# Ring-slot wait for the fp32 count tiles in the non-dense path, and the softmax denominator handling in the attention layers' normalisation

A Trainium2 kernel in raw Bass, reviewed for correctness before it was run.

## The reference

~~~python
import numpy as np
import jax
import jax.numpy as jnp
def _softmax(x, axis=-1):
    return jax.nn.softmax(x, axis=axis)
def _gelu(x):
    return jax.nn.gelu(x, approximate=True)
def _silu(x):
    return jax.nn.silu(x)
def _sigmoid(x):
    return jax.nn.sigmoid(x)
def _layernorm(x, axis=-1, eps=1e-05):
    m = jnp.mean(x, axis=axis, keepdims=True)
    v = jnp.var(x, axis=axis, keepdims=True)
    return (x - m) / jnp.sqrt(v + eps)
def _scatter_add(tgt, idx, src, axis=0):
    return tgt.at[idx].add(src)
def _segment_sum(src, seg, n):
    return jax.ops.segment_sum(src, seg, n)
kernel_name = 'mk_gnn_preln_d4_gnn_r16_358d30'
def setup_inputs(seed: int=0):
    np.random.seed(seed)
    _w = jnp.asarray
    def _rec_inputs():
        import jax
        import jax.numpy as jnp
        _gk = jax.random.key(seed)
        x = -0.0005121 + 1.001 * jax.random.normal(jax.random.fold_in(_gk, 1), (3125, 64), jnp.float32)
        src = jax.random.randint(jax.random.fold_in(_gk, 2), (100000,), 0, 3125, jnp.int32)
        dst = jax.random.randint(jax.random.fold_in(_gk, 3), (100000,), 0, 3125, jnp.int32)
        _o = jnp.argsort(dst, stable=True)
        src = src[_o]
        dst = dst[_o]
        edge_attr_64 = -8.16379e-05 + 0.999858 * jax.random.normal(jax.random.fold_in(_gk, 12), (100000, 64), jnp.float32)
        return (x, src, dst, edge_attr_64)
    x, src, dst, edge_attr_64 = _rec_inputs()
    def _L0_gnn_setup():
        import jax, jax.numpy as jnp
        import numpy as np
        N_NODES = 3125
        N_EDGES = 37500
        D = 64
        H = 4
        L = 4
        NEG_SLOPE = 0.2
        def _gat_layer(h, src_e, dst_e, W, al, ar, b):
            fs = (h @ W).reshape(N_NODES, H, D)
            el = jnp.einsum('nhd,hd->nh', fs, al)
            er = jnp.einsum('nhd,hd->nh', fs, ar)
            e = jax.nn.leaky_relu(el[src_e] + er[dst_e], NEG_SLOPE)
            m = jax.ops.segment_max(e, dst_e, num_segments=N_NODES)
            m = jax.lax.stop_gradient(m)
            ex = jnp.exp(e - m[dst_e])
            denom = jax.ops.segment_sum(ex, dst_e, num_segments=N_NODES)
            alpha = ex / denom[dst_e]
            msg = alpha[:, :, None] * fs[src_e]
            rst = jax.ops.segment_sum(msg, dst_e, num_segments=N_NODES)
            rst = rst + b.reshape(1, H, D)
            return rst.sum(axis=1)
        key = jax.random.key(seed)
        ks = jax.random.split(key, 9)
        feat = jax.random.normal(ks[0], (N_NODES, D), dtype=jnp.float32)
        src = jax.random.randint(ks[1], (N_EDGES,), 0, N_NODES, dtype=jnp.int32)
        dst = jax.random.randint(ks[2], (N_EDGES,), 0, N_NODES, dtype=jnp.int32)
        Ws = jax.random.normal(ks[3], (L, D, H * D), dtype=jnp.float32) / np.sqrt(D)
        attn_l = jax.random.normal(ks[4], (L, H, D), dtype=jnp.float32) / np.sqrt(D)
        attn_r = jax.random.normal(ks[5], (L, H, D), dtype=jnp.float32) / np.sqrt(D)
        gat_bias = jax.random.normal(ks[6], (L, H * D), dtype=jnp.float32) * 0.02
        h_bias = jax.random.normal(ks[7], (D,), dtype=jnp.float32) * 0.02
        return {'feat': feat, 'src': src, 'dst': dst, 'Ws': Ws, 'attn_l': attn_l, 'attn_r': attn_r, 'gat_bias': gat_bias, 'h_bias': h_bias}
    _L0_gnn_all = _L0_gnn_setup()
    _L0_gnn_in = {k: v for k, v in _L0_gnn_all.items() if k in ('Ws', 'attn_l', 'attn_r', 'gat_bias', 'h_bias')}
    del _L0_gnn_all
    def _L1_gnn_setup():
        import jax, jax.numpy as jnp
        import numpy as np
        N, D = (6250, 64)
        E, DE = (100000, 64)
        MSG_H, MSG_OUT = (128, 64)
        NODE_H = 128
        LN_EPS = 1e-05
        key = jax.random.key(seed)
        ks = jax.random.split(key, 10)
        def glorot(k, shape):
            fan_in = shape[0]
            return jax.random.normal(k, shape, jnp.float32) / jnp.sqrt(jnp.float32(fan_in))
        return {'nodes': jax.random.normal(ks[0], (N, D), jnp.float32), 'edges': jax.random.normal(ks[1], (E, DE), jnp.float32), 'senders': jax.random.randint(ks[2], (E,), 0, N, jnp.int32), 'receivers': jax.random.randint(ks[3], (E,), 0, N, jnp.int32), 'msg_W1': glorot(ks[4], (2 * D + DE, MSG_H)), 'msg_b1': jnp.zeros((MSG_H,), jnp.float32), 'msg_W2': glorot(ks[5], (MSG_H, MSG_OUT)), 'msg_b2': jnp.zeros((MSG_OUT,), jnp.float32), 'node_W1': glorot(ks[6], (D + MSG_OUT, NODE_H)), 'node_b1': jnp.zeros((NODE_H,), jnp.float32), 'node_W2': glorot(ks[7], (NODE_H, D)), 'node_b2': jnp.zeros((D,), jnp.float32), 'ln_scale': jnp.ones((D,), jnp.float32), 'ln_offset': jnp.zeros((D,), jnp.float32)}
    _L1_gnn_all = _L1_gnn_setup()
    _L1_gnn_in = {k: v for k, v in _L1_gnn_all.items() if k in ('msg_W1', 'msg_b1', 'msg_W2', 'msg_b2', 'node_W1', 'node_b1', 'node_W2', 'node_b2', 'ln_scale', 'ln_offset')}
    del _L1_gnn_all
    def _L2_gnn_setup():
        import jax, jax.numpy as jnp
        import numpy as np
        N_NODES = 6250
        N_EDGES = 75000
        H = 64
        L = 3
        BN_EPS = 1e-05
        key = jax.random.key(seed)
        ks = jax.random.split(key, 6)
        scale = 1.0 / np.sqrt(H)
        x = jax.random.normal(ks[0], (N_NODES, H), jnp.float32)
        edge_index = jax.random.randint(ks[1], (2, N_EDGES), 0, N_NODES)
        Wl = jax.random.normal(ks[2], (L, H, H), jnp.float32) * scale
        Wr = jax.random.normal(ks[3], (L, H, H), jnp.float32) * scale
        b = jnp.zeros((L, H), jnp.float32)
        gamma = jnp.ones((L, H), jnp.float32)
        beta = jnp.zeros((L, H), jnp.float32)
        Wp = jax.random.normal(ks[4], (H, L * H), jnp.float32) * (1.0 / np.sqrt(L * H))
        bp = jnp.zeros((H,), jnp.float32)
        return {'x': x, 'edge_index': edge_index, 'Wl': Wl, 'Wr': Wr, 'b': b, 'gamma': gamma, 'beta': beta, 'Wp': Wp, 'bp': bp}
    _L2_gnn_all = _L2_gnn_setup()
    _L2_gnn_in = {k: v for k, v in _L2_gnn_all.items() if k in ('Wl', 'Wr', 'b', 'gamma', 'beta', 'Wp', 'bp')}
    del _L2_gnn_all
    def _L3_gnn_setup():
        import jax, jax.numpy as jnp
        import numpy as np
        N_NODES = 6250
        N_EDGES = 100000
        D_IN = 64
        D_OUT = 64
        key = jax.random.key(seed)
        k1, k2, k3, k4 = jax.random.split(key, 4)
        x = jax.random.normal(k1, (N_NODES, D_IN), dtype=jnp.float32)
        W = jax.random.normal(k2, (D_OUT, D_IN), dtype=jnp.float32) * 0.1
        b = jax.random.normal(k3, (D_OUT,), dtype=jnp.float32) * 0.1
        edge_index = jax.random.randint(k4, (2, N_EDGES), 0, N_NODES, dtype=jnp.int64 if jax.config.jax_enable_x64 else jnp.int32)
        return {'x': x, 'W': W, 'b': b, 'edge_index': edge_index}
    _L3_gnn_all = _L3_gnn_setup()
    _L3_gnn_in = {k: v for k, v in _L3_gnn_all.items() if k in ('W', 'b')}
    del _L3_gnn_all
    return {'x': x, 'src': src, 'dst': dst, 'edge_attr_64': edge_attr_64, 'L0_gnn_Ws': _L0_gnn_in['Ws'], 'L0_gnn_attn_l': _L0_gnn_in['attn_l'], 'L0_gnn_attn_r': _L0_gnn_in['attn_r'], 'L0_gnn_gat_bias': _L0_gnn_in['gat_bias'], 'L0_gnn_h_bias': _L0_gnn_in['h_bias'], 'L1_gnn_msg_W1': _L1_gnn_in['msg_W1'], 'L1_gnn_msg_b1': _L1_gnn_in['msg_b1'], 'L1_gnn_msg_W2': _L1_gnn_in['msg_W2'], 'L1_gnn_msg_b2': _L1_gnn_in['msg_b2'], 'L1_gnn_node_W1': _L1_gnn_in['node_W1'], 'L1_gnn_node_b1': _L1_gnn_in['node_b1'], 'L1_gnn_node_W2': _L1_gnn_in['node_W2'], 'L1_gnn_node_b2': _L1_gnn_in['node_b2'], 'L1_gnn_ln_scale': _L1_gnn_in['ln_scale'], 'L1_gnn_ln_offset': _L1_gnn_in['ln_offset'], 'L2_gnn_Wl': _L2_gnn_in['Wl'], 'L2_gnn_Wr': _L2_gnn_in['Wr'], 'L2_gnn_b': _L2_gnn_in['b'], 'L2_gnn_gamma': _L2_gnn_in['gamma'], 'L2_gnn_beta': _L2_gnn_in['beta'], 'L2_gnn_Wp': _L2_gnn_in['Wp'], 'L2_gnn_bp': _L2_gnn_in['bp'], 'L3_gnn_W': _L3_gnn_in['W'], 'L3_gnn_b': _L3_gnn_in['b']}
def reference(x, src, dst, edge_attr_64, L0_gnn_Ws, L0_gnn_attn_l, L0_gnn_attn_r, L0_gnn_gat_bias, L0_gnn_h_bias, L1_gnn_msg_W1, L1_gnn_msg_b1, L1_gnn_msg_W2, L1_gnn_msg_b2, L1_gnn_node_W1, L1_gnn_node_b1, L1_gnn_node_W2, L1_gnn_node_b2, L1_gnn_ln_scale, L1_gnn_ln_offset, L2_gnn_Wl, L2_gnn_Wr, L2_gnn_b, L2_gnn_gamma, L2_gnn_beta, L2_gnn_Wp, L2_gnn_bp, L3_gnn_W, L3_gnn_b):
    import jax
    import jax.numpy as jnp
    def _L0_gnn_ref(feat, src, dst, Ws, attn_l, attn_r, gat_bias, h_bias):
        import jax, jax.numpy as jnp
        import numpy as np
        N_NODES = 3125
        N_EDGES = 37500
        D = 64
        H = 4
        L = 4
        NEG_SLOPE = 0.2
        def _gat_layer(h, src_e, dst_e, W, al, ar, b):
            fs = (h @ W).reshape(N_NODES, H, D)
            el = jnp.einsum('nhd,hd->nh', fs, al)
            er = jnp.einsum('nhd,hd->nh', fs, ar)
            e = jax.nn.leaky_relu(el[src_e] + er[dst_e], NEG_SLOPE)
            m = jax.ops.segment_max(e, dst_e, num_segments=N_NODES)
            m = jax.lax.stop_gradient(m)
            ex = jnp.exp(e - m[dst_e])
            denom = jax.ops.segment_sum(ex, dst_e, num_segments=N_NODES)
            alpha = ex / denom[dst_e]
            msg = alpha[:, :, None] * fs[src_e]
            rst = jax.ops.segment_sum(msg, dst_e, num_segments=N_NODES)
            rst = rst + b.reshape(1, H, D)
            return rst.sum(axis=1)
        loops = jnp.arange(N_NODES, dtype=src.dtype)
        src_e = jnp.concatenate([src, loops])
        dst_e = jnp.concatenate([dst, loops])
        h = feat
        for i in range(L):
            h = _gat_layer(h, src_e, dst_e, Ws[i], attn_l[i], attn_r[i], gat_bias[i])
        return h + h_bias
    def _L1_gnn_ref(nodes, edges, senders, receivers, msg_W1, msg_b1, msg_W2, msg_b2, node_W1, node_b1, node_W2, node_b2, ln_scale, ln_offset):
        import jax, jax.numpy as jnp
        import numpy as np
        N, D = (6250, 64)
        E, DE = (100000, 64)
        MSG_H, MSG_OUT = (128, 64)
        NODE_H = 128
        LN_EPS = 1e-05
        x = jnp.concatenate([nodes[senders], nodes[receivers], edges], axis=-1)
        h = jax.nn.relu(x @ msg_W1 + msg_b1)
        messages = jax.nn.relu(h @ msg_W2 + msg_b2)
        agg = jax.ops.segment_sum(messages, receivers, num_segments=nodes.shape[0])
        y = jnp.concatenate([nodes, agg], axis=-1)
        y = jax.nn.relu(y @ node_W1 + node_b1)
        y = y @ node_W2 + node_b2
        mean = jnp.mean(y, axis=-1, keepdims=True)
        var = jnp.var(y, axis=-1, keepdims=True)
        y = (y - mean) * jax.lax.rsqrt(var + LN_EPS) * ln_scale + ln_offset
        return nodes + y
    def _L2_gnn_ref(x, edge_index, Wl, Wr, b, gamma, beta, Wp, bp):
        import jax, jax.numpy as jnp
        import numpy as np
        N_NODES = 6250
        N_EDGES = 75000
        H = 64
        L = 3
        BN_EPS = 1e-05
        src, dst = (edge_index[0], edge_index[1])
        n = x.shape[0]
        deg = jax.ops.segment_sum(jnp.ones((src.shape[0],), x.dtype), dst, num_segments=n)
        inv_deg = (1.0 / jnp.maximum(deg, 1.0))[:, None]
        h = x
        layer_outputs = []
        for i in range(L):
            agg = jax.ops.segment_sum(h[src], dst, num_segments=n) * inv_deg
            h = agg @ Wl[i].T + b[i] + h @ Wr[i].T
            mu = h.mean(axis=0)
            var = h.var(axis=0)
            h = gamma[i] * (h - mu) * jax.lax.rsqrt(var + BN_EPS) + beta[i]
            h = jax.nn.relu(h)
            layer_outputs.append(h)
        h_cat = jnp.concatenate(layer_outputs, axis=-1)
        return h_cat @ Wp.T + bp
    def _L3_gnn_ref(x, W, b, edge_index):
        import jax, jax.numpy as jnp
        import numpy as np
        N_NODES = 6250
        N_EDGES = 100000
        D_IN = 64
        D_OUT = 64
        N = x.shape[0]
        loop = jnp.arange(N, dtype=edge_index.dtype)
        src = jnp.concatenate([edge_index[0], loop])
        dst = jnp.concatenate([edge_index[1], loop])
        E = src.shape[0]
        h = x @ W.T + b
        ones = jnp.ones((E,), dtype=h.dtype)
        deg = jax.ops.segment_sum(ones, src, num_segments=N)
        deg_inv_sqrt = jnp.where(deg > 0, jax.lax.rsqrt(jnp.maximum(deg, 1.0)), 0.0)
        norm = deg_inv_sqrt[src] * deg_inv_sqrt[dst]
        msg = norm[:, None] * h[src]
        agg_sum = jax.ops.segment_sum(msg, dst, num_segments=N)
        cnt = jax.ops.segment_sum(ones, dst, num_segments=N)
        out = agg_sum / jnp.maximum(cnt, 1.0)[:, None]
        return out
    edge_index = jnp.stack([src, dst])
    h = jnp.maximum(_layernorm(x, axis=-1), 0.0)
    x = x + _L0_gnn_ref(h, src, dst, L0_gnn_Ws, L0_gnn_attn_l, L0_gnn_attn_r, L0_gnn_gat_bias, L0_gnn_h_bias)
    h = jnp.maximum(_layernorm(x, axis=-1), 0.0)
    x = x + _L1_gnn_ref(h, edge_attr_64, src, dst, L1_gnn_msg_W1, L1_gnn_msg_b1, L1_gnn_msg_W2, L1_gnn_msg_b2, L1_gnn_node_W1, L1_gnn_node_b1, L1_gnn_node_W2, L1_gnn_node_b2, L1_gnn_ln_scale, L1_gnn_ln_offset)
    h = jnp.maximum(_layernorm(x, axis=-1), 0.0)
    x = x + _L2_gnn_ref(h, edge_index, L2_gnn_Wl, L2_gnn_Wr, L2_gnn_b, L2_gnn_gamma, L2_gnn_beta, L2_gnn_Wp, L2_gnn_bp)
    h = jnp.maximum(_layernorm(x, axis=-1), 0.0)
    x = x + _L3_gnn_ref(h, L3_gnn_W, L3_gnn_b, edge_index)
    return x
_drawn_inputs = setup_inputs
def setup_inputs(seed=0):
    import zlib
    import numpy as np
    out = dict(_drawn_inputs(seed))
    spreads = {'L1_gnn_msg_b1': (0.0, 0.275),
     'L1_gnn_msg_b2': (0.0, 0.1),
     'L1_gnn_node_b1': (0.0, 2.0),
     'L1_gnn_node_b2': (0.0, 0.8),
     'L1_gnn_ln_scale': (1.0, 0.2),
     'L1_gnn_ln_offset': (0.0, 0.46),
     'L2_gnn_b': (0.0, 2.0),
     'L2_gnn_gamma': (1.0, 0.534),
     'L2_gnn_beta': (0.0, 0.504),
     'L2_gnn_bp': (0.0, 0.449)}
    factors = {'L0_gnn_attn_r': 49.952, 'L0_gnn_h_bias': 8.0, 'L3_gnn_W': 8.0, 'L3_gnn_b': 64.0}
    for name, (base, spread) in spreads.items():
        noise = np.random.default_rng([zlib.crc32(name.encode()), seed]).standard_normal(out[name].shape)
        drawn = base * np.exp(spread * noise) if base else spread * noise
        out[name] = jnp.asarray(drawn.astype(out[name].dtype))
    for name, factor in factors.items():
        out[name] = (out[name] * factor).astype(out[name].dtype)
    return out
~~~

## The kernel before

This version passed the check below.

Parts that the change does not touch are left out, as marked.

~~~python
from contextlib import ExitStack
import numpy as np
import concourse.bass as bass
from concourse import mybir
from concourse.alu_op_type import AluOpType as ALU
f32 = mybir.dt.float32
bf16 = mybir.dt.bfloat16
f16 = mybir.dt.float16
i32 = mybir.dt.int32
ACT = mybir.ActivationFunctionType
AX = mybir.AxisListType
N, E, D = 3125, 100000, 64
P = 128
T = (N + P - 1) // P
NP = T * P
TAIL = N - (T - 1) * P
HEADS, L0, L2, HID = 4, 4, 3, 128
DA = D + 1
BANK = 512
EXACT = 2048
BIG = 1.0e30
CT = 7
NCC = CT * P
NCH = (E + P - 1) // P
FULL = E // P
LASTE = E - FULL * P
PADD = 1 << 15
WN = 8
NW = NP // WN
WPT = P // WN
KEYS = T * WN
RNG = 1024
OHR = 4
GW = [BANK] * (N // BANK) + [N % BANK]
NGR = len(GW)
BAND = 64.0
RC, PB = 7, 2
NBLKS = NGR * T
W_AT, E_AT, TR_AT, SC_AT = (2, 5, 8, 11), (4, 9, 14, 19), 16, 19
NORM_AT, MIN_AT = tuple(a + 3 for a in W_AT), tuple(a + 3 for a in E_AT)
GE = 4 * P
NGE = (NCH + 3) // 4
ZR = 4
RING = 5
PASSES = L2 + 1
def tiles_of(gi):
    return range(4 * gi, min(4 * gi + 4, T))
def build(nc, x_in, src_in, dst_in, attr_in, W0, al0, ar0, gb0, hb0, mW1, mb1, mW2, mb2, nW1, nb1,
          nW2, nb2, lnS, lnO, Wl2, Wr2, b2_, gam2, bet2, Wp2, bp2, W3, b3, out):
    ctx = ExitStack()
    with ctx:
        def sb(name, shape, dt=f32):
            return ctx.enter_context(nc.sbuf_tensor(name, shape, dt))
        def sem(name):
            return ctx.enter_context(nc.semaphore(name))
        def dram(name, shape, dt=f32):
            return nc.dram_tensor(name, shape, dt, kind="Internal").ap()
# ... lines 58 to 104 left out
        WX = sb("WX", [DA, L0, HEADS, DA])
        WL = sb("WL", [D, L0 + 1, 2 * HEADS])
# ... lines 107 to 109 left out
        AW = 37900
# ... lines 111 to 128 left out
        KT = share("build", P, [RNG])
# ... lines 130 to 143 left out
        G = share("gat", P, [T, HEADS, DA])
        num = share("gat", P, [T, HEADS, DA])
        Eb = share("gat", P, [2, HEADS, BANK])
        cring = share("gat", P, [RC, BANK])
# ... lines 148 to 171 left out
        nbf = share("gat", 1, [2 * HEADS])
        rec = share("gat", P, [HEADS])
        tmp = share("gat", P, [HEADS, DA])
        lamv = share("gat", P, [HEADS])
# ... lines 176 to 205 left out
        yT = share("late", D, [NP])
        cnt = share("late", P, [RING, NP], f16)
        cnt32 = cnt.rearrange("p r n -> p (r n)").bitcast(f32)[:, 0:2 * NP].rearrange("p (r n) -> p r n", r=2)
        tab = share("late", P, [T, D])
        assert at["late"] <= at["msg"]
        ps = ctx.enter_context(nc.psum_tensor("ps", [128, 8 * BANK], f32))
# ... lines 212 to 338 left out
        s_parts = sem("feature_parts_made")
        s_ring = [sem(f"counts_tile_landed{i}") for i in range(RING)]
        s_ringf = sem("counts_tile_used")
        s_aggp = sem("sums_in_psum")
        s_aggT = sem("layer_sums_copied")
# ... lines 344 to 349 left out
        s_xd = sem("layer_added_to_x")
        s_gate = sem("gates_passed_late")
        s_out = sem("output_ready")
        s_outst = sem("output_stored")
# ... lines 354 to 376 left out
        def _(eng):
# ... lines 378 to 392 left out
                    eng.dma_start(WX[D:DA, l, :, 0:D], gb0[l].rearrange("(o h d) -> o h d", o=1, h=HEADS)).then_inc(s_w0, 16)
                eng.dma_start(hbb[:, :], hb0.unsqueeze(0).to_broadcast([P, D])).then_inc(s_w0, 16)
                eng.dma_start(W1b[:, :], mW1[D:2 * D, :]).then_inc(s_w1, 16)
                eng.dma_start(W1ca[0:D, :], mW1[2 * D:3 * D, :]).then_inc(s_w1, 16)
                eng.dma_start(W1ca[D:2 * D, :], mW1[0:D, :]).then_inc(s_w1, 16)
                eng.dma_start(W2s[:, :], mW2).then_inc(s_w1, 16)
                eng.dma_start(b1c[:, :], mb1.unsqueeze(1)).then_inc(s_w1, 16)
                eng.dma_start(b2b[:, :], mb2.unsqueeze(0).to_broadcast([P, D])).then_inc(s_w1, 16)
                eng.dma_start(nW1s[:, :], nW1).then_inc(s_w1, 16)
                eng.dma_start(nW2s[:, :], nW2).then_inc(s_w1, 16)
                eng.dma_start(nb1c[:, :], nb1.unsqueeze(1)).then_inc(s_w1, 16)
                eng.dma_start(nb2b[:, :], nb2.unsqueeze(0).to_broadcast([P, D])).then_inc(s_w1, 16)
                eng.dma_start(lnSb[:, :], lnS.unsqueeze(0).to_broadcast([P, D])).then_inc(s_w1, 16)
                eng.dma_start(lnOb[:, :], lnO.unsqueeze(0).to_broadcast([P, D])).then_inc(s_w1, 16)
                eng.dma_start(wnat[:, 0:3, :], Wl2.rearrange("l o k -> o l k")).then_inc(s_w2, 16)
                eng.dma_start(wnat[:, 3:6, :], Wr2.rearrange("l o k -> o l k")).then_inc(s_w2, 16)
                eng.dma_start(wnat[:, 6:9, :], Wp2.rearrange("o (l k) -> o l k", l=L2)).then_inc(s_w2, 16)
                eng.dma_start(wnat[:, 9, :], W3).then_inc(s_w2, 16)
                for k, v in enumerate((b2_, gam2, bet2)):
                    eng.dma_start(bnc[:, k, :], v.rearrange("l d -> d l")).then_inc(s_w2, 16)
                eng.dma_start(bpb[:, :], bp2.unsqueeze(0).to_broadcast([P, D])).then_inc(s_w2, 16)
                eng.dma_start(b3b[:, :], b3.unsqueeze(0).to_broadcast([P, D])).then_inc(s_w2, 16)
            def store_tile(t, b):
                take(eng, b_cA[b], 1)
                eng.dma_start(c32_d[:, :, bass.ds(t * P, P)].rearrange("b a d -> a b d"), c32s[:, b]).then_inc(b_st32[b], 16)
                take(eng, b_16b[b], 1)
                eng.dma_start(c16_d[:, :, bass.ds(t * P, P)].rearrange("b a d -> a b d"), c16s[:, b]).then_inc(b_st16[b], 16)
            with nc.allow_non_contiguous_dma("runs of a tile's receivers"):
                with eng.Fori(0, T // 2) as t2:
                    for b in range(2):
                        store_tile(t2 * 2 + b, b)
                for t in range(T // 2 * 2, T):
                    store_tile(t, t % 2)
            for b in range(2):
                eng.wait_ge(b_st32[b], 16)
                eng.wait_ge(b_st16[b], 16)
            barrier(eng, 1)
            def load_counts():
                for gi in range(NGR):
                    for t in range(T):
                        i = gi * T + t
                        eng.wait_ge(g_cfree, i + 1)
                        eng.dma_start(cring[:, i % RC, 0:w_of(gi)], c32_d[t, :, gi * BANK:gi * BANK + w_of(gi)])\
                           .then_inc(g_cl[i % RC], 16)
                take(eng, g_cfree, NBLKS)
            with eng.Fori(0, L0) as layer:
                load_counts()
                take(eng, g_nb["SP"], 1)
                count = bands(eng, layer)
                with eng.If(count > 1):
                    with eng.Fori(1, count):
                        load_counts()
            barrier(eng, 2)
            with nc.allow_non_contiguous_dma("rows of nodes"):
                eng.wait_ge(s_h, 2)
                eng.dma_start(h_d.rearrange("(t p) d -> p t d", p=P), h[:, :, :]).then_inc(m_hst, 16)
                eng.wait_ge(s_invd, 1)
                eng.dma_start(invd_d.rearrange("(t p) -> p t", p=P), invd[:, :]).then_inc(s_invst, 16)
                eng.wait_ge(s_invst, 16)
                eng.dma_start(invd_b, invd_d.unsqueeze(0).to_broadcast([128, NP])).then_inc(s_invb, 16)
                for g in range(NGE):
                    b = g % ZR
                    if g >= ZR:
                        eng.wait_ge(m_zfs, g - ZR + 1)
                        eng.wait_ge(m_dbf, g - ZR + 1)
                    lo, n = g * GE, min(E - g * GE, GE)
                    eng.dma_start(dstb[:, b, 0:n], dst_in[lo:lo + n].unsqueeze(0).to_broadcast([P, n])).then_inc(m_db[b], 16)
                    eng.dma_start(zin[:, b, 0:n // P, 0:D], attr_in[lo:lo + n // P * P, :].rearrange("(k p) d -> p k d", p=P))\
                       .then_inc(m_at[b], 16)
                    if n % P:
                        eng.dma_start(zin[0:n % P, b, n // P, 0:D], attr_in[lo + n // P * P:lo + n, :]).then_inc(m_at[b], 16)
            barrier(eng, 3)
            with eng.If(is_dense(eng) == 1):
                with eng.Fori(0, PASSES) as layer:
                    for t in range(T):
                        wait_reg(eng, s_ringf, layer * T + (t + 1), s_gate)
                        eng.dma_start(cnt[:, t % RING, :], c16_d[t, :, :]).then_inc(s_ring[t % RING], 16)
            with eng.If(is_dense(eng) == 0):
                with eng.Fori(0, PASSES) as layer:
                    for t in range(T):
                        wait_reg(eng, s_ringf, layer * T + (t + RING - 1), s_gate)
                        eng.dma_start(cnt32[:, t % 2, :], c32_d[t, :, :]).then_inc(s_ring[t % 2], 16)
            eng.wait_ge(s_out, 1)
            with nc.allow_non_contiguous_dma("rows of nodes"):
                eng.dma_start(out[0:(T - 1) * P, :].rearrange("(t p) d -> p t d", p=P), x[:, 0:T - 1, :]).then_inc(s_outst, 16)
            eng.dma_start(out[(T - 1) * P:N, :], x[0:TAIL, T - 1, :]).then_inc(s_outst, 16)
            eng.wait_ge(s_outst, 32)
        @block.gpsimd
        def _(eng):
            eng.memset(ds_i[:, 0, CT - 1, :], PADD)
            eng.memset(ds_i[:, 1, CT - 1, :], 0)
            eng.memset(x[:, T - 1, :], 0.0)
            eng.drain().then_inc(s_epad, 1)
            eng.memset(ident[:, :], 0.0)
            eng.memset(ones16[:, :], 1.0)
            eng.memset(zeros16[:, :], 0.0)
            eng.iota(iota_wi[:, :], pattern=[[WN, NW + 1]], base=0, channel_multiplier=0)
            eng.iota(nid_i[:, :], pattern=[[P, T]], base=0, channel_multiplier=1)
            eng.drain()
            eng.affine_select(out=ident[:, :], in_=ident[:, :], compare_op=ALU.not_equal, fill=1.0,
                              base=0, pattern=[[-1, 128]], channel_multiplier=1)
            eng.tensor_copy(iota_w[:, :], iota_wi[:, :])
            eng.tensor_copy(nid[:, :], nid_i[:, :])
            eng.drain()
            eng.iota(iota_wi[:, 0:NW], pattern=[[BANK, NW]], base=0, channel_multiplier=0)
            eng.drain()
            eng.tensor_copy(wofs[:, :], iota_wi[:, 0:NW])
            eng.drain()
            eng.iota(iota_wi[:, 0:KEYS], pattern=[[1, KEYS]], base=0, channel_multiplier=0)
            eng.drain()
            eng.tensor_copy(iota_k[:, :], iota_wi[:, 0:KEYS])
            eng.tensor_copy(iota_h[:, :], iota_wi[:, 0:P])
            eng.drain().then_inc(s_const, 1)
            eng.wait_ge(s_rng, 1)
            eng.memset(osum, 0.0)
            eng.drain()
            eng.sem_inc(b_st16[0], 16)
            eng.sem_inc(b_st16[1], 16)
            eng.sem_inc(b_deg[0], 1)
            eng.sem_inc(b_deg[1], 1)
            def cast_tile(b):
                take(eng, b_cB[b], 1)
                take(eng, b_st16[b], 16)
                take(eng, b_deg[b], 1)
                eng.tensor_copy(c16s[:, b], c32s[:, b]).then_inc(b_16a[b], 1)
                eng.tensor_tensor(osum, osum, c32s[:, b], ALU.add)
                eng.drain().then_inc(b_16b[b], 1)
                eng.sem_inc(b_pool[b], 1)
            with eng.Fori(0, T // 2):
                for b in range(2):
                    cast_tile(b)
            for t in range(T // 2 * 2, T):
                cast_tile(t % 2)
            eng.wait_ge(s_bad, 1)
            eng.partition_all_reduce(dmax[:, 1:2], dmax[:, 0:1], P, bass.bass_isa.ReduceOp.max)
            eng.drain().then_inc(s_dmax, 1)
            barrier(eng, 1)
            def stationary_rows(rows):
                take(eng, g_gq, 1)
                for c in range(1, T // 5):
                    j = slice(5 * c, 5 * c + 5)
                    eng.tensor_tensor(G[:, j, :, 0:D], rows[:, j, :].unsqueeze(2).to_broadcast([P, 5, HEADS, D]),
                                      gm[:, j, :].unsqueeze(3).to_broadcast([P, 5, HEADS, D]), ALU.mult).then_inc(g_g, 1)
            with eng.Fori(0, L0) as layer:
                stationary_rows(hnew)
                eng.tensor_copy(h[:, :, :], hnew).then_inc(g_pc, 1)
                take(eng, g_nb["POOL"], 1)
                count = bands(eng, layer)
                with eng.If(count > 1):
                    with eng.Fori(1, count):
                        stationary_rows(h[:, :, :])
            barrier(eng, 2)
            eng.iota(iota_pi, pattern=[[1, P]], base=0, channel_multiplier=0)
            eng.iota(tofs_i, pattern=[[P, T]], base=0, channel_multiplier=0)
            eng.drain()
            eng.tensor_copy(iota_p, iota_pi)
            eng.tensor_copy(tofs, tofs_i)
            eng.drain().then_inc(s_const, 1)
            eng.wait_ge(m_hst, 16)
            for g in range(NGE):
                b = g % ZR
                if g >= ZR:
                    eng.wait_ge(m_zfp, g - ZR + 1)
                for k in range(4):
                    eng.indirect_dma_start(out=zin[:, b, k, D:2 * D], out_offset=None, in_=h_d,
                                           in_offset=bass.IndirectOffsetOnAxis(ap=sT[:, 4 * g + k:4 * g + k + 1], axis=0))\
                       .then_inc(m_ld[b], 16)
            barrier(eng, 3)
        @block.scalar
        def _(eng):
# ... lines 563 to 574 left out
            def evict_tile(b):
                take(eng, b_st32[b], 16)
                take(eng, b_pool[b], 1)
                for wp in range(WPT // 2):
                    window_pair(None, b, wp)
                eng.drain().then_inc(b_cA[b], 1)
                eng.sem_inc(b_cB[b], 1)
# ... lines 582 to 608 left out
            def keep_tile(t, first):
                r = rows_of(t)
                eng.wait_ge(g_hn, t + 1)
                kept = num[0:r, t] if first else tmp[0:r]
                eng.activation(kept, hn_ps[0:r].rearrange("p (h d) -> p h d", h=HEADS), ACT.Copy).then_inc(g_num, 1)
                if not first:
# ... lines 615 to 703 left out
        def _(eng):
# ... lines 705 to 953 left out
            def sums(k):
                wait_reg(eng, s_parts, k + 1, s_gate)
                with eng.If(is_dense(eng) == 1):
                    for g in range(0, N, BANK):
                        w = min(BANK, N - g)
                        eng.matmul(allT_ps[:, g:g + w], hp12[:, 0, :], zeros16[:, 0:w], start=True, stop=False,
                                   skip_group_check=True)
                    with eng.Fori(0, T // RING) as r:
                        for b in range(RING):
                            wait_reg(eng, s_ring[b], (k * (T // RING) + r + 1) * 16, s_gate)
                            for part in (hp12, hp3):
                                lhs = part[:, bass.ds(r * RING + b, 1), :].rearrange("p o c -> p (o c)")
                                for g in range(0, N, BANK):
                                    w = min(BANK, N - g)
                                    last = eng.matmul(allT_ps[:, g:g + w], lhs, cnt[:, b, g:g + w], start=False,
                                                      stop=False, skip_group_check=True)
                            last.then_inc(s_ringf, 1)
                    for g in range(0, N, BANK):
                        w = min(BANK, N - g)
# ... lines 973 to 975 left out
                with eng.If(is_dense(eng) == 0):
                    for t in range(T):
                        n = T // 2 + (T % 2 if t % 2 == 0 else 0)
                        wait_reg(eng, s_ring[t % 2], (k * n + (t // 2 + 1)) * 16, s_gate)
                        for g in range(0, N, BANK):
                            w = min(BANK, N - g)
                            last = eng.matmul(allT_ps[0:D, g:g + w], tab[:, t, :], cnt32[:, t % 2, g:g + w],
                                              start=(t == 0), stop=(t == T - 1))
                        last.then_inc(s_ringf, 1)
                    eng.drain().then_inc(s_aggp, 1)
                wait_reg(eng, s_aggT, k + 1, s_gate)
            transpose_features(1)
            with eng.Fori(0, L2) as layer:
# ... lines 989 to 993 left out
                last.then_inc(s_y, 1)
                wait_reg(eng, s_hTall, layer + 1, s_gate)
                for t in range(T):
                    last = eng.matmul(tiles_ps[:, t, :], hTall[:, t * P:(t + 1) * P], iw[:, :], start=True, stop=True)
                last.then_inc(s_back, 1)
                wait_reg(eng, s_xd, layer + 1, s_gate)
            transpose_features(2)
            for t in range(T):
# ... lines 1002 to 1010 left out
        def _(eng):
            V = nc.vector
            def normed(k, inp, outp, relu, xc, sq):
                V.tensor_reduce(stat[:, :], inp[:, :, :], AX.X, ALU.add)
                V.drain()
                V.tensor_scalar(stat[:, :], stat[:, :], 1.0 / D, None, ALU.mult)
                V.drain()
                V.tensor_tensor(xc, inp[:, :, :], stat[:, :].unsqueeze(2).to_broadcast([P, T, D]), ALU.subtract)
# ... lines 1019 to 1024 left out
                eng.wait_ge(s_std, k)
                V.reciprocal(rstd[:, :], std[:, :])
                V.drain()
                V.tensor_tensor(sq, xc, rstd[:, :].unsqueeze(2).to_broadcast([P, T, D]), ALU.mult)
                V.drain()
                if relu:
                    V.tensor_scalar(outp, sq, 0.0, None, ALU.max)
                else:
                    V.tensor_copy(outp, sq)
                V.drain()
            eng.wait_ge(s_edges, 16 * 6)
            V.tensor_scalar(bits_i[:, 0], ds_i[:, 0], 3, None, ALU.logical_shift_right)
            V.tensor_scalar(bits_i[:, 1], ds_i[:, 0], WN - 1, None, ALU.bitwise_and)
            V.tensor_scalar(bits_i[:, 2], ds_i[:, 1], 7, None, ALU.logical_shift_right)
            V.tensor_scalar(bits_i[:, 3], ds_i[:, 1], P - 1, None, ALU.bitwise_and)
            V.tensor_copy(edge_f[:, 2], ds_i[:, 0])
            V.tensor_copy(edge_f[:, 3], ds_i[:, 1])
# ... lines 1042 to 1048 left out
            for i in range(CT):
                V.tensor_scalar(ind[:, i, :], iota_w, edge_f[:, 2, i, P - 1:P], None, ALU.is_gt)
            V.drain().then_inc(s_ind, 1)
            eng.wait_ge(s_keyp, 1)
            V.tensor_copy(dT[:, :], eT_ps[:, 2, :]).then_inc(s_keyc, 1)
            V.tensor_copy(sT[:, :], eT_ps[:, 3, :]).then_inc(s_keyc, 1)
            eng.wait_ge(s_w0, 16 * 11)
            V.memset(WL[:, :, :], 0.0)
            V.memset(WX[:, :, :, D:DA], 0.0)
            V.drain()
            V.memset(WX[D:DA, :, :, D:DA], 1.0)
            for l in range(L0):
                for k in range(2):
                    V.tensor_tensor(wprod, WX[0:D, l, :, 0:D], alr[:, k, l, :, :], ALU.mult)
                    V.drain()
                    V.tensor_reduce(WL[:, l, k * HEADS:(k + 1) * HEADS], wprod, AX.X, ALU.add)
                    V.drain()
            V.drain().then_inc(s_WL, 1)
            eng.wait_ge(s_lo, 1)
            V.tensor_copy(rng_f[:, :], lo_ps)
            ends = ends_ps[:, :, 0:4 * NGE].rearrange("p k (g m) -> p k g m", m=4)
            V.tensor_copy(mr_f[:, 0, :], ends[:, 0, :, 0])
            V.tensor_copy(mr_f[:, 1, :], ends[:, 1, :, 3])
            V.drain()
            V.scalar_tensor_tensor(rng_g[:, :], rng_f[:, 0:NW], float(RNG), rng_f[:, 1:NW + 1], ALU.mult, ALU.add)
            V.tensor_scalar(mr_s[:, :, :], mr_f[:, :, :], 7, None, ALU.logical_shift_right)
            V.drain()
            V.tensor_scalar(rng[:, :], rng_g[:, :], 1.0, None, ALU.add)
            V.tensor_scalar(mr_t[:, :], mr_s[:, 1, :], float(T - 1), None, ALU.min)
            V.drain()
            V.scalar_tensor_tensor(mrng[:, :], mr_s[:, 0, :], 64.0, mr_t[:, :], ALU.mult, ALU.add)
            V.drain().then_inc(s_rng, 1)
            eng.wait_ge(s_x, 32)
            eng.wait_ge(s_keyc, 4)
            normed(1, x, h[:, :, :], True, c32s[:, 0, :, 0:D], c32s[:, 1, :, 0:D])
            def count_tile(t):
                for k in range(WPT):
                    w = t * WPT + k
                    lo, hi = window(eng, w)
                    with eng.Fori(lo, hi) as c:
                        take(eng, b_free, 1)
                        slot = eng.snap((c + w) % OHR)
                        V.tensor_scalar(hi1h[:, bass.ds(slot, 1), :].rearrange("p o c -> p (o c)"), iota_h,
                                        hiT[:, bass.ds(c, 1)], None, ALU.is_equal)
                        V.tensor_scalar(key1h[:, bass.ds(slot, 1), :].rearrange("p o c -> p (o c)"), iota_k,
                                        wofs[:, bass.ds(w, 1)], KT[:, bass.ds(c, 1)], ALU.add, ALU.is_equal).then_inc(b_made, 1)
            with eng.Fori(0, T) as t:
                count_tile(t)
            eng.wait_ge(s_deg, 1)
            V.tensor_copy(deg[:, :], deg_ps)
            V.drain()
            V.tensor_reduce(dmax[:, 0:1], deg[:, :], AX.X, ALU.max)
            V.drain().then_inc(s_bad, 1)
            eng.wait_ge(s_dmax, 1)
            V.tensor_reduce(odeg[:, :], osum, AX.X, ALU.add)
            V.tensor_scalar(dense_i[0:1, 0:1], dmax[0:1, 1:2], float(EXACT), None, ALU.is_le)
            barrier(eng, 1)
            V.tensor_copy(hnew, h[:, :, :])
            V.drain().then_inc(s_h, 1)
            V.sem_inc(g_pfree, PB)
            V.sem_inc(g_cfree, RC)
            def normalize(t, first):
                r = rows_of(t)
                if not first:
                    eng.wait_ge(g_num, t + 1)
                    V.tensor_scalar(lamv[0:r], tmp[0:r, :, D], 0.0, 2 * BIG, ALU.is_gt, ALU.mult)
                    V.drain()
                    V.scalar_tensor_tensor(lamv[0:r], lamv[0:r], -BIG, lam[0:r, t, :], ALU.add, ALU.min)
                    V.drain()
                    V.tensor_tensor(mnew[0:r], Mx[0:r, t, :], lamv[0:r], ALU.max)
                    V.drain()
                    V.tensor_tensor(df[0:r, 0, :], Mx[0:r, t, :], mnew[0:r], ALU.subtract)
                    V.tensor_tensor(df[0:r, 1, :], lamv[0:r], mnew[0:r], ALU.subtract)
                    V.drain().then_inc(g_df, 1)
                    V.tensor_copy(Mx[0:r, t, :], mnew[0:r])
                    eng.wait_ge(g_ff, t + 1)
                    V.tensor_tensor(tmp[0:r], tmp[0:r], ff[0:r, 1, :].unsqueeze(2).to_broadcast([r, HEADS, DA]), ALU.mult)
                    V.tensor_tensor(num[0:r, t], num[0:r, t], ff[0:r, 0, :].unsqueeze(2).to_broadcast([r, HEADS, DA]), ALU.mult)
                    V.drain()
                    V.tensor_tensor(num[0:r, t], num[0:r, t], tmp[0:r], ALU.add)
                    V.drain()
                else:
                    eng.wait_ge(g_num, t + 1)
                V.reciprocal(rec[0:r], num[0:r, t, :, D])
                V.drain()
                V.tensor_tensor(tmp[0:r, :, 0:D], num[0:r, t, :, 0:D], rec[0:r].unsqueeze(2).to_broadcast([r, HEADS, D]),
                                ALU.mult)
                V.drain()
                V.tensor_reduce(hnew[0:r, t, :], tmp[0:r, :, 0:D].rearrange("p h d -> p d h"), AX.X, ALU.add)\
                 .then_inc(g_new, 1)
            def clamp_receivers(gi, hh, frm):
                w = w_of(gi)
                eng.wait_ge(g_ep, gi * HEADS + hh + 1)
                V.tensor_scalar(Eb[:, gi % 2, hh, 0:w], frm[:, 0:w], mbj[:, hh:hh + 1], BAND, ALU.add, ALU.min)\
                 .then_inc(g_ec, 1)
            def layer_pass(first):
                rows = hnew if first else h[:, :, :]
                V.tensor_scalar(a1, a0, boff[:, 0:1], None, ALU.add)
                V.tensor_scalar(mbj, mb[:, 0:HEADS], boff[:, 0:1], None, ALU.subtract)
                V.drain()
                V.tensor_scalar(ac, a1, -BAND, 0.0, ALU.max, ALU.min)
                V.drain().then_inc(g_a, 1)
                V.tensor_scalar(mk, a1, -BAND, None, ALU.is_gt)
                V.tensor_tensor(tt_, sc[:, :, HEADS:2 * HEADS], mbj.unsqueeze(1).to_broadcast([P, T, HEADS]), ALU.add)
                V.drain()
                V.scalar_tensor_tensor(mk, a1, 0.0, mk, ALU.is_le, ALU.mult)
                V.tensor_scalar(uu_, tt_, -BAND, 0.0, ALU.add, ALU.max)
                V.tensor_scalar(tt_, tt_, 0.2, None, ALU.mult)
                V.drain()
                V.scalar_tensor_tensor(lam, uu_, 0.8, tt_, ALU.mult, ALU.add)
                take(eng, g_x, 1)
                V.tensor_tensor(gm, ge, mk, ALU.mult)
                V.drain().then_inc(g_gq, 1)
                V.tensor_copy(G[:, :, :, D], gm)
                V.tensor_tensor(G[:, 0:5, :, 0:D], rows[:, 0:5, :].unsqueeze(2).to_broadcast([P, 5, HEADS, D]),
                                gm[:, 0:5, :].unsqueeze(3).to_broadcast([P, 5, HEADS, D]), ALU.mult).then_inc(g_g0, 1)
                for hh in range(HEADS):
                    clamp_receivers(0, hh, acc_ps[hh])
                for gi in range(NGR):
                    w = w_of(gi)
                    for t in range(T):
                        i = gi * T + t
                        cs = cring[:, i % RC, 0:w]
                        eng.wait_ge(g_cl[i % RC], 16 * (i // RC + 1))
                        if t // 4 == gi:
                            j = t % 4 * P
                            V.tensor_tensor(cs[:, j:min(j + P, w)], cs[:, j:min(j + P, w)], ident[:, 0:min(P, w - j)], ALU.add)
                            V.drain()
                        for hh in range(HEADS):
                            slot = (i % PB) * HEADS + hh
                            if t == 0:
                                eng.wait_ge(g_eb, gi * HEADS + hh + 1)
                            if hh == 0:
                                eng.wait_ge(g_pfree, i + 1)
                            V.scalar_tensor_tensor(prod[:, slot, 0:w], Eb[:, gi % 2, hh, 0:w], qe[:, t, hh:hh + 1], cs,
                                                   ALU.max, ALU.mult).then_inc(g_pr, 1)
                        if gi < NGR - 1 and t in MIN_AT:
                            clamp_receivers(gi + 1, MIN_AT.index(t), e_ps)
                        if gi and t in NORM_AT:
                            if first and gi == 1 and t == NORM_AT[0]:
                                eng.wait_ge(g_pc, 1)
                            normalize(tiles_of(gi - 1)[NORM_AT.index(t)], first)
                normalize(T - 1, first)
                if first:
                    V.tensor_scalar(Mx, num[:, :, :, D], 0.0, 2 * BIG, ALU.is_gt, ALU.mult)
                    V.drain()
                    V.scalar_tensor_tensor(Mx, Mx, -BIG, lam, ALU.add, ALU.min)
                    take(eng, g_pc, 1)
                else:
                    take(eng, g_ff, T)
                for k in range(RC):
                    take(eng, g_cl[k], 16 * (NBLKS // RC))
                for s, n in ((g_pfree, NBLKS), (g_ep, NGR * HEADS), (g_eb, NGR * HEADS), (g_num, T)):
                    take(eng, s, n)
                V.drain()
            V.memset(num, 0.0)
            with eng.Fori(0, L0) as layer:
                take(eng, g_sc, 1)
                V.tensor_copy(sc, sc_ps)
                V.memset(boff, 0.0)
                V.drain()
                V.tensor_reduce(m8[:, 0:HEADS], sc[:, :, 0:HEADS].rearrange("p t h -> p h t"), AX.X, ALU.max)
                V.tensor_reduce(m8[:, HEADS:2 * HEADS], sc[:, :, 0:HEADS].rearrange("p t h -> p h t"), AX.X, ALU.min)
                V.drain()
                V.tensor_scalar(m8[:, HEADS:2 * HEADS], m8[:, HEADS:2 * HEADS], -1.0, None, ALU.mult)
                V.drain().then_inc(g_m8, 1)
                take(eng, g_m8t, 1)
                V.tensor_reduce(m8r, m8_ps, AX.X, ALU.max)
                V.drain()
                V.tensor_copy(m8b, m8r.to_broadcast([2 * HEADS, P]))
# ... lines 1219 to 1224 left out
                V.drain()
                V.tensor_scalar(a0, a0, 0.0, None, ALU.min)
                V.tensor_reduce(nbf[:, HEADS:HEADS + 1], nbf[:, 0:HEADS], AX.X, ALU.max)
                V.drain()
                V.tensor_scalar(nb_i[:, bass.ds(layer, 1)], nbf[:, HEADS:HEADS + 1], 1.0 / BAND, 1.0, ALU.mult, ALU.add)
# ... lines 1230 to 1234 left out
                with eng.If(count > 1):
                    with eng.Fori(1, count):
                        take(eng, g_sc, 1)
                        V.tensor_scalar(boff, boff, BAND, None, ALU.add)
                        V.drain()
                        layer_pass(False)
# ... lines 1241 to 1247 left out
            V.memset(cat[:, :, D:2 * D], 0.0)
            V.tensor_scalar(stat[:, :], deg[:, :], 1.0, None, ALU.max)
            V.drain()
            V.reciprocal(invd[:, :], stat[:, :])
            V.drain().then_inc(s_invd, 1)
            for gi in range(NGR):
# ... lines 1254 to 1268 left out
            def receivers(it, u):
                tlo, thi = edge_tiles(eng, it * ZR + u)
                wait_reg(eng, m_db[u], (it + 1) * 16, m_gate)
                take(eng, m_ohTf, 1)
                V.tensor_scalar(ohT[:, u % 2, :], dstb[:, u, :], nid[:, bass.ds(tlo, 1)], None, ALU.is_equal).then_inc(m_ohT, 1)
                with eng.If(thi > tlo):
                    with eng.Fori(tlo + 1, thi + 1) as tx:
                        t = eng.snap(tx % T)
                        take(eng, m_xf, 1)
                        V.tensor_scalar(ohT[:, 2, :], dstb[:, u, :], nid[:, bass.ds(t, 1)], None, ALU.is_equal).then_inc(m_xr, 1)
            def one_hots(c, t, b):
                for k in range(4):
# ... lines 1281 to 1291 left out
            def edge_group(it, u, begin=False, last=False):
# ... lines 1293 to 1304 left out
                V.drain()
                V.tensor_scalar(msgs[:, q], msgs[:, q], 0.0, None, ALU.max).then_inc(m_ms, 1)
                with eng.If(thi > tlo):
                    with eng.Fori(tlo + 1, thi + 1) as tx:
# ... lines 1309 to 1336 left out
            barrier(eng, 3)
            V.sem_inc(s_ringf, RING)
            normed(4, x, h[:, :, :], True, xc, sq)
            V.memset(aggT, 0.0)
# ... lines 1341 to 1364 left out
            with eng.Fori(0, L2) as layer:
# ... lines 1366 to 1374 left out
                V.drain()
                V.tensor_scalar(bnst[:, 0:1], bnst[:, 0:1], 1.0 / N, None, ALU.mult)
                V.drain()
                V.tensor_scalar(yT[:, 0:N], yT[:, 0:N], bnst[:, 0:1], None, ALU.subtract)
                V.drain()
                V.tensor_tensor_reduce(out=aggT[0:D, :], in0=yT[:, 0:N], in1=yT[:, 0:N], scale=1.0, scalar=0.0,
# ... lines 1381 to 1383 left out
                eng.wait_ge(s_bns, layer + 1)
                V.reciprocal(bnst[:, 7:8], bnst[:, 2:3])
                V.drain()
                V.tensor_tensor(bnst[:, 5:6], bnst[:, 7:8], bnc[:, 1, bass.ds(layer, 1)], ALU.mult)
# ... lines 1388 to 1397 left out
            V.tensor_tensor(y, tiles64_ps, b3b[:, :].unsqueeze(1).to_broadcast([P, T, D]), ALU.add).then_inc(s_xd, 1)
            V.tensor_scalar(stat[:, :], odeg[:, :], 1.0, None, ALU.add).then_inc(s_var, 1)
            eng.wait_ge(s_std, 6)
            V.reciprocal(dinv[:, :], std[:, :])
            V.drain()
            V.tensor_tensor(tab, y, dinv[:, :].unsqueeze(2).to_broadcast([P, T, D]), ALU.mult)
            V.tensor_scalar(stat[:, :], deg[:, :], 1.0, None, ALU.add)
            V.drain()
            V.reciprocal(rstd[:, :], stat[:, :])
            V.drain()
            V.tensor_tensor(rstd[:, :], rstd[:, :], dinv[:, :], ALU.mult)
# ... lines 1409 to 1416 left out
_INS = ['x', 'src', 'dst', 'edge_attr_64', 'L0_gnn_Ws', 'L0_gnn_attn_l', 'L0_gnn_attn_r', 'L0_gnn_gat_bias',
# ... lines 1418 to 1420 left out
def kernel(**inputs):
# ... lines 1422 to 1425 left out
    for name in _INS:
        a = np.ascontiguousarray(inputs[name])
        arrays[f"in_{name}_dram"] = a
        args.append(nc.dram_tensor(f"in_{name}_dram", a.shape, mybir.dt.from_np(a.dtype), kind="ExternalInput").ap())
    args.append(nc.dram_tensor("out_0_dram", [N, D], f32, kind="ExternalOutput").ap())
# ... lines 1431 to 1434 left out
~~~

## The change

The first edit ties each load of an fp32 count tile to the consumption of the tile that last held its slot. This includes the step from one pass to the next, where 25 tiles over two slots put two consecutive loads in the same slot. The second edit floors the attention denominators at `1.0 / BIG` before the reciprocal. A receiver with no edge in any band of source scores so far then yields a finite zero row, and ordinary denominators are left as they are.

~~~diff
--- before.py
+++ after.py
@@ -469,9 +469,9 @@
                         eng.dma_start(cnt[:, t % RING, :], c16_d[t, :, :]).then_inc(s_ring[t % RING], 16)
             with eng.If(is_dense(eng) == 0):
                 with eng.Fori(0, PASSES) as layer:
                     for t in range(T):
-                        wait_reg(eng, s_ringf, layer * T + (t + RING - 1), s_gate)
+                        wait_reg(eng, s_ringf, layer * T + (max(t - 1, 0) + RING), s_gate)
                         eng.dma_start(cnt32[:, t % 2, :], c32_d[t, :, :]).then_inc(s_ring[t % 2], 16)
             eng.wait_ge(s_out, 1)
             with nc.allow_non_contiguous_dma("rows of nodes"):
                 eng.dma_start(out[0:(T - 1) * P, :].rearrange("(t p) d -> p t d", p=P), x[:, 0:T - 1, :]).then_inc(s_outst, 16)
@@ -1128,9 +1128,11 @@
                     V.tensor_tensor(num[0:r, t], num[0:r, t], tmp[0:r], ALU.add)
                     V.drain()
                 else:
                     eng.wait_ge(g_num, t + 1)
-                V.reciprocal(rec[0:r], num[0:r, t, :, D])
+                V.tensor_scalar(rec[0:r], num[0:r, t, :, D], 1.0 / BIG, None, ALU.max)
+                V.drain()
+                V.reciprocal(rec[0:r], rec[0:r])
                 V.drain()
                 V.tensor_tensor(tmp[0:r, :, 0:D], num[0:r, t, :, 0:D], rec[0:r].unsqueeze(2).to_broadcast([r, HEADS, D]),
                                 ALU.mult)
                 V.drain()
~~~

## The check

The check is the build for the chip, then a run in the instruction-level simulator with its race detector on. The run must end, and the outputs must be finite and agree with the reference within bounds. The ways it can end:

A. it passes
B. a data race: two accesses to the same memory (SBUF, PSUM or DRAM) that nothing orders, a PSUM bank conflict among them
C. a semaphore race: a wait that different increments can meet, or an increment or clear that is not ordered with a wait and can change what the wait sees
D. deadlock or hang: instructions wait on each other for ever, whether the build finds the cycle, the simulator stops, or the run times out
E. NaN or inf turns up in an output or on the way
F. wrong values: finite, but they differ from the reference by more than the check allows
G. a read of memory that was never written or still holds another tile's data, or an access out of bounds
H. the build refuses the kernel: no space, an operand or instruction that the hardware rules do not allow, or a check of the builder such as low-precision accumulation
I. the chip stops the program with an error

## The review, before the run

**Slot reuse of `cnt32`, non-dense path.** The SP queue writes `cnt32[:, t % 2, :]`. The tensor engine reads it in `sums` and adds one to `s_ringf` per tile. VectorE seeds that semaphore with `V.sem_inc(s_ringf, RING)`, so after c tiles it holds 5 + c. T is 25, which is odd, so tile 24 of one pass and tile 0 of the next both use slot 0.
- Tile 0 of pass L now waits for 25L + 5, so every earlier tile has been consumed, tile 24 of the previous pass included. The old value, 25L + 4, left that tile possibly still in use.
- Tile 1 waits for 25L + 5. Its slot's last user, tile 23 of the previous pass, is done at 25(L-1) + 24 + 5, which is lower.
- Tile t ≥ 2 waits for 25L + t + 4, which means tile t-2 of this pass is consumed. This equals the old value.

**Deadlock.** Tile 0 of pass L needs only reads from earlier passes. At L = 0 it needs 5, which the seed supplies. Tile t needs tile t-2 consumed, and that tile was loaded earlier on the same queue. The consumer's `(k * n + (t // 2 + 1)) * 16` uses n = 13 for slot 0 and 12 for slot 1, which matches the loads per slot. `t` is a Python integer, so `max(t - 1, 0)` is resolved at build time, and the expression has the same form as before.

**Is that branch run?** `dense_i` compares the largest degree with `EXACT` = 2048. With 100000 random edges over 3125 nodes the mean degree is 32, so the dense path should run. Its wait is unchanged. The edited branch only has to build.

**`rec` in `normalize`.** Among the accesses shown, VectorE alone writes and reads `rec`. The order is now `tensor_scalar`, drain, in-place `reciprocal`, drain, multiply, drain. The previous call's multiply has drained before the next call overwrites `rec`. The in-place instruction names identical input and output elements, so no element is read after another element's write.

**`num` reads.** On the first pass ScalarE writes `num[0:r, t]` and VectorE waits on `g_num`. On later passes VectorE writes it and drains. The new instruction reads the same `num[0:r, t, :, D]` at the same place as the old reciprocal. The later multiply still reads `num`, so no buffer is released earlier. No semaphore increment was added or removed, and `g_new` still rides on the final reduce.

**Build.** `tensor_scalar` with `None` and `ALU.max` already appears in `normed`. Both operands are fp32 `[r, HEADS]`, and the strided input is the one the old reciprocal took. No storage is added.

**Numerics.** The floor is 1e-30, a normal fp32 value, and its reciprocal, 1e30, is finite. The risk would be a true denominator below the floor.
- Source exponents are limited by `V.tensor_scalar(ac, a1, -BAND, 0.0, ALU.max, ALU.min)`. By the leaky-ReLU factoring, an active edge contributes at least about exp(0.2 · -64) = 2.8e-6. Even exp(-64), about 1.6e-28, is above the floor.
- In later bands the two partial sums are rescaled relative to `mnew`, their maximum, so one factor is exp(0) = 1.
- An empty first band gives 0 · 1e30 = 0, where 0 · inf would be NaN.

Nonzero denominators therefore pass unchanged.

**Least trust.** The factoring behind the denominator bound deserves the least trust, since the exponential calls on ScalarE and the body of `wait_reg` are not shown. Neither was edited, and the margin to 1e-30 is large. With one band, self-loops keep every denominator positive, so results match the earlier version.

Chances: A 95%, B 1%, C 0.5%, D 1%, E 0.5%, F 1%, G 0.5%, H 0.4%, I 0.1%.

Forecast: A

## The result

The version passed the check. It also gave the right result on a Trainium2 chip.

## An earlier try

An earlier version of this change failed with a data race:

~~~text
RaceCondition: Single-core race (core 0)
WRITE(arena) without proper synchronization with prior op WRITE(arena) that updates counts_tile_landed0 to 208, but this WRITE only waited on counts_tile_landed0 >= 192. Both are SDMA packets (numbered per (queue, engine) ring, over the whole run, in the order their producers registered them): prior is packets on HWDGE queue of SP (qSPDynamicHW) engines 0,1,2,3,4,5,6,7,8,9,10,11,12,13,14,15 (#1210 on engine 0); current is packets on HWDGE queue of SP (qSPDynamicHW) engines 0,1,2,3,4,5,6,7,8,9,10,11,12,13,14,15 (#1211 on engine 0): same ring (engine 0), but no packet from #1210 up to (not inclu [cut]
Prior Instruction I-1894 :  SP DMACopy out=[dt.float32@arena_set+11200:[[37900, 128], [1, 3200]]] in=[dt.float32@c32_d_set+9830400:[[3200, 128], [1, 3200]]] queue=qSPDynamicHW mode=Copy oob_is_err=True cce_op=AluOpType.bypass single_packet=False ant_dge_precooked=True  update:S[counts_tile_landed0]+=16
[cut]
~~~

From that version to this one:

~~~diff
--- before.py
+++ after.py
@@ -11,19 +11,19 @@
 AX = mybir.AxisListType
 N, E, D = 3125, 100000, 64
 P = 128
 T = (N + P - 1) // P
 NP = T * P
 TAIL = N - (T - 1) * P
 HEADS, L0, L2, HID = 4, 4, 3, 128
 DA = D + 1
 BANK = 512
-EXACT = 2
+EXACT = 2048
 BIG = 1.0e30
 CT = 7
 NCC = CT * P
 NCH = (E + P - 1) // P
 FULL = E // P
 LASTE = E - FULL * P
 PADD = 1 << 15
 WN = 8
 NW = NP // WN
@@ -464,19 +464,19 @@
             barrier(eng, 3)
             with eng.If(is_dense(eng) == 1):
                 with eng.Fori(0, PASSES) as layer:
                     for t in range(T):
                         wait_reg(eng, s_ringf, layer * T + (t + 1), s_gate)
                         eng.dma_start(cnt[:, t % RING, :], c16_d[t, :, :]).then_inc(s_ring[t % RING], 16)
             with eng.If(is_dense(eng) == 0):
                 with eng.Fori(0, PASSES) as layer:
                     for t in range(T):
-                        wait_reg(eng, s_ringf, layer * T + (t + RING - 1), s_gate)
+                        wait_reg(eng, s_ringf, layer * T + (max(t - 1, 0) + RING), s_gate)
                         eng.dma_start(cnt32[:, t % 2, :], c32_d[t, :, :]).then_inc(s_ring[t % 2], 16)
             eng.wait_ge(s_out, 1)
             with nc.allow_non_contiguous_dma("rows of nodes"):
                 eng.dma_start(out[0:(T - 1) * P, :].rearrange("(t p) d -> p t d", p=P), x[:, 0:T - 1, :]).then_inc(s_outst, 16)
             eng.dma_start(out[(T - 1) * P:N, :], x[0:TAIL, T - 1, :]).then_inc(s_outst, 16)
             eng.wait_ge(s_outst, 32)
         @block.gpsimd
         def _(eng):
             eng.memset(ds_i[:, 0, CT - 1, :], PADD)
@@ -1123,19 +1123,21 @@
                     V.tensor_copy(Mx[0:r, t, :], mnew[0:r])
                     eng.wait_ge(g_ff, t + 1)
                     V.tensor_tensor(tmp[0:r], tmp[0:r], ff[0:r, 1, :].unsqueeze(2).to_broadcast([r, HEADS, DA]), ALU.mult)
                     V.tensor_tensor(num[0:r, t], num[0:r, t], ff[0:r, 0, :].unsqueeze(2).to_broadcast([r, HEADS, DA]), ALU.mult)
                     V.drain()
                     V.tensor_tensor(num[0:r, t], num[0:r, t], tmp[0:r], ALU.add)
                     V.drain()
                 else:
                     eng.wait_ge(g_num, t + 1)
-                V.reciprocal(rec[0:r], num[0:r, t, :, D])
+                V.tensor_scalar(rec[0:r], num[0:r, t, :, D], 1.0 / BIG, None, ALU.max)
+                V.drain()
+                V.reciprocal(rec[0:r], rec[0:r])
                 V.drain()
                 V.tensor_tensor(tmp[0:r, :, 0:D], num[0:r, t, :, 0:D], rec[0:r].unsqueeze(2).to_broadcast([r, HEADS, D]),
                                 ALU.mult)
                 V.drain()
                 V.tensor_reduce(hnew[0:r, t, :], tmp[0:r, :, 0:D].rearrange("p h d -> p d h"), AX.X, ALU.add)\
                  .then_inc(g_new, 1)
             def clamp_receivers(gi, hh, frm):
                 w = w_of(gi)
                 eng.wait_ge(g_ep, gi * HEADS + hh + 1)
~~~

## Which parts matter

Each of these was run through the same check:

- the change without its part at lines 473 to 473 (from `wait_reg(eng, s_ringf, layer * T + (t + RING - 1), s_gate)`) of the kernel before: passed the check
- the change without its part at lines 1132 to 1132 (from `V.reciprocal(rec[0:r], num[0:r, t, :, D])`) of the kernel before: passed the check

## Why

**Which branch the passing run took.** `dense_i` compares the largest receiver degree with `EXACT` = 2048. With 100000 edges over 3125 nodes the mean degree is 32, so `is_dense` should be 1 and the load with the edited wait should not execute. The runs fit this. With the old line 473 put back the check passed, while the earlier try, with `EXACT = 2`, failed in that very load.

**What the old wait lacked.** `V.sem_inc(s_ringf, RING)` seeds 5 and each consumed tile adds 1. Tile 0 of pass 1 waited for 25 + 0 + 4 = 29, which is 5 plus 24 tiles, so the wait proved only tiles 0 to 23 consumed. Because T = 25 is odd, tile 24 of pass 0 and tile 0 of pass 1 both use slot `t % 2` = 0.

The race message matches these numbers. The prior write reads `c32_d` at offset 9830400 = 24 × 128 × 3200, so it is tile 24. It brings `counts_tile_landed0` to 208 = 13 × 16, the thirteenth load into slot 0. The later write had only 192 = 12 × 16 behind it, the landing of tile 22. Both are on the same SP queue. The Trainium skill page "DMA: Bandwidth & Descriptors" says that sharing a queue or engine does not order the writes of two DMAs and that the completion semaphore does.

**What orders it now.** `layer * T + (max(t - 1, 0) + RING)` gives 30 for tile 0 of pass 1, which means all 25 tiles of pass 0 are consumed. The tensor engine waits on `s_ring[t % 2]` before reading a tile and adds to `s_ringf` on that tile's last matmul. The value 30 therefore covers both the landing and the reading of tile 24. For t ≥ 1 the term added to `layer * T` is t + 4, as before, so only tile 0 of each pass changed.

**Slips close by (none run).** `t - 1 + RING` without the `max` is the old expression again, with the same race. `t + RING + 1` would make the first load wait for 6 with only 5 seeded. The tensor engine's first increment needs that load, so neither could proceed.

**The denominator floor.** `V.tensor_scalar(rec[0:r], num[0:r, t, :, D], 1.0 / BIG, None, ALU.max)` is followed by `V.drain()` and then by the in-place `V.reciprocal(rec[0:r], rec[0:r])`. The new drain is needed because the reciprocal reads what the instruction before it wrote. The Trainium skill page "VectorE: DVE Perf Modes" reports stale reads between consecutive VectorE instructions with no semaphore between them. Leaving the drain out would leave that read unordered (not run). The drain that already stood after the old reciprocal now orders the in-place result before the multiply.

Any denominator above 1e-30 is unchanged by the floor. A zero one becomes 1e30 after the reciprocal, and 0 · 1e30 is 0 where 0 · inf would be NaN. Without the floor the check also passed, so these inputs did not need it to pass.

**Not settled.** No run shown has the new wait with `EXACT` low enough to take the non-dense branch. That the race is gone there rests on the counting above. No run shows a receiver with an empty band. The earlier try also had the old reciprocal, but its reported failure concerns only the count tiles.

## On a chip

The chip run gave the right result, but by the degree count it should also have taken the dense branch, so it says nothing about the edited wait under real DMA timing. That rests on the code (`EXACT` = 2048 against a mean degree of 32). Nothing shown runs the non-dense branch with the new wait, in the simulator or on the chip.

## The review in hindsight

The forecast was right. For the edited wait, the useful steps were counting `s_ringf` tile by tile from the seed of 5, and noticing that the odd tile count puts tile 24 and the next pass's tile 0 in one slot. The remark "The old value, 25L + 4, left that tile possibly still in use" is what the earlier try's race message shows.

The review also judged that the dense path would run and that "The edited branch only has to build"; the run with the old wait put back agrees. For `rec`, it closed the new dependency by listing the drains in order. The place it trusted least, the bound on small denominators, was not measured by any run shown; the passing run agrees with it as far as these inputs go. No real flaw stands out.

## What to carry to other kernels

When a ring of slots is reused across passes, check the step from the last tile of one pass to the first of the next. If the tile count is not a multiple of the slot count, the wait that is right inside a pass can be one short there. The writes of two DMAs on one queue are not ordered by the queue, so the wait must prove that the slot's last load has landed and been used. When a fix sits in a branch chosen by the data, set the threshold so that a run takes that branch: here the check passed with the faulty wait in place, and of the runs shown only the try with `EXACT = 2` exposed it.
